# A change to a kernel

A Trainium2 kernel in raw Bass. Each change is traced through the code before it is run; then its result is given, and at the end why.

## The inputs

The reference program's inputs, by name, type and shape:

~~~text
x: float32 [3125, 256]
src: int32 [50000]
dst: int32 [50000]
L0_gnn_thetas: float32 [3, 256, 256]
L0_gnn_phis: float32 [3, 256, 256]
L0_gnn_gammas: float32 [3, 256]
L0_gnn_betas: float32 [3, 256]
L0_mix_wq: float32 [256, 256]
L0_mix_bq: float32 [256]
L0_mix_wk: float32 [256, 256]
L0_mix_bk: float32 [256]
L0_mix_wv: float32 [256, 256]
L0_mix_bv: float32 [256]
L0_mix_wo: float32 [256, 256]
L0_mix_bo: float32 [256]
L0_ffn_gamma: float32 [256]
L0_ffn_beta: float32 [256]
L0_ffn_Wr: float32 [256, 8]
L0_ffn_br: float32 [8]
L0_ffn_W1: float32 [8, 256, 512]
L0_ffn_b1: float32 [8, 512]
L0_ffn_W2: float32 [8, 512, 256]
L0_ffn_b2: float32 [8, 256]
~~~

## The kernel

This version passes the check below. Parts that the changes do not touch are left out, as marked.

~~~python
from contextlib import ExitStack
import numpy as np
import concourse.bass as bass
# ... lines 4 to 9 stand in the diff
ACT = mybir.ActivationFunctionType
AX_X = mybir.AxisListType.X
RMAX = bass.bass_isa.ReduceOp.max
P = 128
N = 3125
D = 256
H2 = D // P
NT = -(-N // P)
NP = NT * P
LAST = N - (NT - 1) * P
NE = 50000
EB = 125
NB = NE // EB
CB = 20
NC = NB // CB
SB = 10
NS = NB // SB
LAYERS = 3
# ... lines 28 to 35 stand in the diff
DH = D // HEADS
EXPERTS = 8
HID = 512
EPS = 1e-5
U = 5
def build(nc, t, out):
    ctx = ExitStack()
    with ctx:
        def sb(name, shape, dt=F32):
            return ctx.enter_context(nc.sbuf_tensor(name, shape, dt))
        phase_sems = []
        def sem(name):
            phase_sems.append(nc.alloc_semaphore(name=name))
            return phase_sems[-1]
# ... lines 50 to 54 left out
        def end_phase():
# ... lines 56 to 59 left out
                        pool.sem_clear(s)
# ... lines 61 to 67 stand in the diff
        lo_dram = dram("lo_dram", (NE,), F16)
# ... lines 69 to 74 stand in the diff
        a_rows = [dram(f"a_rows{l}", (ROWS, D)) for l in range(LAYERS)]
        def flat(ap):
            return ap.rearrange("p a b -> p (a b)")
        held = ctx.enter_context(nc.semaphore("held"))
        def hold(eng, semaphore, value):
            eng.wait_ge(semaphore, value)
            eng.sem_inc(held, 1)
        iota = sb("iota", [P, WIN], F16)
        iota_p = sb("iota_p", [P, 1])
        ident = sb("ident", [P, P])
        rowid = sb("rowid", [P, NT], I32)
# ... lines 86 to 94 stand in the diff
            return c2.enter_context(nc.sbuf_tensor(name, shape, dt))
        oh_hi = sb2("oh_hi", [EB, NB, NT], F16)
        dv_e = sb2("dv_e", [EB, NB])
        within = sb2("within", [P, NS, SB + 1, NT])
# ... lines 99 to 101 left out
        with ExitStack() as c1:
            def sb1(name, shape, dt=F32):
                return c1.enter_context(nc.sbuf_tensor(name, shape, dt))
# ... lines 105 to 127 left out
            bin_f = sb1("bin_f", [P, NT])
# ... lines 129 to 131 left out
            zbins = sb1("zbins", [P, BINS])
            picked = sb1("picked", [P, 4, BINS])
# ... lines 134 to 140 stand in the diff
                sem("bins_made"), sem("bins_summed"), sem("earlier_made"), sem("ranks_ready"))
            tq_i = sb1("tq_i", [P, 2, NT], I32)
            tq_f = sb1("tq_f", [P, 2, NT])
            idv = sb1("idv", [P, NT], I32)
# ... lines 145 to 152 stand in the diff
            small_i = sb1("small_i", [1, 2], I32)
            wf = sb1("wf", [1, P])
            loaded, loaded_x = sem("loaded"), sem("loaded_x")
            made = sem("made")
            dve1 = sem("dve1")
            turned, oh_ready, oh_used = sem("turned"), sem("oh_ready"), sem("oh_used")
# ... lines 159 to 165 stand in the diff
                @block.gpsimd
                def _(pool):
                    pool.iota(iota[:], [[1, WIN]], base=0, channel_multiplier=0,
                              allow_small_or_imprecise_dtypes=True).then_inc(made, 1)
# ... lines 170 to 182 left out
                    pool.wait_ge(made, 10)
                    pool.affine_select(out=upto[:], in_=upto[:], compare_op=ALU.is_gt, fill=0.0, base=0,
                                       pattern=[[1, P]], channel_multiplier=-1).then_inc(made, 1)
# ... lines 186 to 196 stand in the diff
                    r = "(g r e) -> r g e"
                    sp.dma_start(src_r[:], t["src"].rearrange(r, g=q4, r=100)).then_inc(loaded, 16)
                    sp.dma_start(dst_r[:], t["dst"].rearrange(r, g=q4, r=100)).then_inc(loaded, 16)
# ... lines 200 to 256 left out
                def _(dve):
                    count = [0]
                    def step(ins, made=None):
                        ins.then_inc(dve1, 1)
                        count[0] += 1
                        dve.wait_ge(dve1, count[0])
                        if made is not None:
                            dve.sem_inc(made, 1)
# ... lines 265 to 269 left out
                    step(dve.tensor_copy(lo_f[:], lo_i[:]), columns_made)
# ... lines 271 to 276 stand in the diff
                    step(dve.tensor_copy(hi_e[:], ps[1][0:EB, 0:NB]))
# ... lines 278 to 283 stand in the diff
                            dve.tensor_tensor(
                                oh_lo[i][:], iota[0:EB, 0:P].unsqueeze(1).broadcast_to([EB, CB, P]),
# ... lines 286 to 289 left out
                    step(dve.tensor_scalar(ge[:], node_f[:], float(MID), None, ALU.is_ge))
# ... lines 291 to 302 stand in the diff
                    step(ins)
# ... lines 304 to 317 left out
                    for g in range(-(-NT // 4)):
                        m = min(4, NT - 4 * g)
                        dve.wait_ge(ranks_ready, g + 1)
                        for h in range(4 * g, 4 * g + m):
                            ins = dve.tensor_tensor(picked[:, h % 4, :], ps[g][:, (h % 4) * BINS:(h % 4 + 1) * BINS],
# ... lines 323 to 329 left out
                    step(dve.tensor_copy(q_h[:], tq_f[:, 1, :]))
# ... lines 331 to 350 stand in the diff
                    step(dve.tensor_copy(small[:, 0:1], small_i[:, 1:2]))
# ... lines 352 to 360 stand in the diff
                return c3.enter_context(nc.sbuf_tensor(name, shape, dt))
# ... lines 362 to 377 left out
            tab_i = sb3("tab_i", [P, WIN], I32)
            gnum_i = sb3("gnum_i", [WIN // 4, 4], I32)
            gnum = sb3("gnum", [WIN // 4, 4])
            tcmp = sb3("tcmp", [WIN // 4, 4, NT - 1])
# ... lines 382 to 387 stand in the diff
            made2, dve2 = sem("made2"), sem("dve2")
# ... lines 389 to 392 left out
            win_done, win_read = sem("win_done"), sem("win_read")
# ... lines 394 to 401 left out
                    step(c, c % 2, c + 2 < NC, c + 3 < NC)
# ... lines 403 to 409 stand in the diff
                                       pattern=[[1, EB]], channel_multiplier=-1).then_inc(made2, 1)
                    pool.memset(pad_row[:], 0.0).then_inc(made2, 1)
                    pool.wait_ge(made2, 4)
                    pool.iota(pad_row[:, :, D:D + 1].bitcast(I32).rearrange("p a o -> p (a o)"), [[P, 2]], base=N,
                              channel_multiplier=1).then_inc(made2, 1)
# ... lines 415 to 421 left out
                def _(sp):
                    windows = sp.value_load(nwin[0:1, 0:1], min_val=1, max_val=NW)
                    with sp.Fori(0, windows) as w:
                        with sp.Fori(0, NC // 2) as j:
                            for i in range(2):
                                hold(sp, lot_ready, w * NC + 2 * j + i + 1)
                                sp.dma_start(lo_bc[i][:], lo_dram[bass.ds((2 * j + i) * (CB * EB), CB * EB)]
                                             .partition_broadcast(P)).then_inc(lo_loaded[i], 16)
                        hold(sp, table_made, w + 1)
                        sp.dma_start(table_dram[bass.ds(w, 1)].rearrange("o p g -> (o p) g"), tab_i[:]
# ... lines 432 to 438 stand in the diff
                        pe.wait_ge(lot_ready, cc + 3)
# ... lines 440 to 450 left out
                    def before(cc, c, i, qd):
                        pe.wait_ge(eq_masked, cc * QD + qd + 1)
                        for b in range(4 * qd, 4 * qd + 4):
                            r = ps[2 + 2 * i + b // 10][0:EB, (b % 10) * 2 * NT:(b % 10) * 2 * NT + NT]
                            rhs = oh_hi[:, bass.ds(c * CB + b, 1), :].rearrange("e a b -> e (a b)")
                            mm = pe.matmul(r, eqm[qd % 2][:, b % 4, :], rhs, start=False,
                                           stop=b % 10 == 9, skip_group_check=True)
# ... lines 458 to 463 stand in the diff
                            pairs(cc, i, 0)
# ... lines 465 to 485 left out
                        pe.matmul(ps[7][:, 0:WIN], zero2[:, 0:P], zero2[:, 0:WIN], start=True, stop=False,
                                  skip_group_check=True)
                        front(w * NC, 0, 0, lambda qd: None)
                        front(w * NC + 1, 1, 1, lambda qd: None)
# ... lines 490 to 495 stand in the diff
                    some = EXPERTS * NT // PADS
# ... lines 497 to 506 left out
                        def step(c, i, fronts, loads):
                            cc = w * NC + c
                            act.wait_ge(gq_ready, cc + 1)
                            for hb in range(2):
                                b0, b1 = (0, 12) if hb == 0 else (12, CB)
                                for b in range(b0, b1):
                                    ins = act.activation(far[hb][:, b - b0, :], iota[0:EB, 0:P], ACT.Abs,
                                                         bias=gq[i][:, b, 1:2], scale=-1.0)
                                ins.then_inc(far_ready, 1)
                                act.wait_ge(far_ready, cc * 2 + hb + 1)
                                act.wait_ge(hot_used, cc * CB + hot0 - 2 * CB + b1)
                                act.activation(ohq[i][:, b0:b1, :], far[hb][:, 0:b1 - b0, :], ACT.Relu, bias=1.0,
                                               scale=-1.0).then_inc(ohq_ready, 1)
                        chunk_steps(act, step)
                @block.vector
                def _(dve):
                    count = [0]
                    def step1(ins):
                        ins.then_inc(dve2, 1)
                        count[0] += 1
                        dve.wait_ge(dve2, count[0])
                    windows = dve.value_load(nwin[0:1, 0:1], min_val=1, max_val=NW)
                    dve.sem_inc(lot_ready, 2)
                    dve.sem_inc(r_read, 2)
                    dve.sem_inc(hot_used, hot0)
# ... lines 532 to 538 stand in the diff
                    with dve.Fori(0, windows) as w:
                        def one_hots(c, i):
                            cc = w * NC + c
                            for h in range(CB // SB):
                                one = bass.ds(c * (CB // SB) + h, 1)
                                ins = dve.scalar_tensor_tensor(
# ... lines 545 to 560 left out
                        def pick(cc, c, i):
                            dve.wait_ge(r_ready, cc + 1)
                            for hb in range(2):
                                c0 = bass.ds(c * CB + hb * (CB // 2), CB // 2)
                                ins = dve.tensor_tensor(
# ... lines 566 to 574 left out
                        def step(c, i, fronts, loads):
                            cc = w * NC + c
                            dve.wait_ge(gq_ready, cc + 1)
                            for qd in range(QD):
                                if fronts:
# ... lines 580 to 586 stand in the diff
                                one_hots(c + 3, 1 - i)
                            if fronts:
                                dve.wait_ge(ohq_ready, cc * 2 + 2)
                                pick(cc + 2, c + 2, i)
                        for c in range(3):
                            one_hots(c, c % 2)
                            if c < 2:
                                for qd in range(QD):
                                    mask(w * NC + c, qd)
# ... lines 596 to 602 stand in the diff
                        dve.wait_ge(table_chain, w * 2 + 1)
                        dve.tensor_reduce(tsum[:], tcmp[:], AX_X, ALU.add).then_inc(table_chain, 1)
                        dve.wait_ge(table_chain, w * 2 + 2)
# ... lines 606 to 611 stand in the diff
        c4 = ExitStack()
        ctx.callback(c4.close)
        def sb4(name, shape, dt=F32):
            return c4.enter_context(nc.sbuf_tensor(name, shape, dt))
        cR = ExitStack()
        ctx.callback(cR.close)
        def sbr(name, shape, dt=F32):
            return cR.enter_context(nc.sbuf_tensor(name, shape, dt, side="right"))
# ... lines 620 to 627 left out
        tab = sbr("tab", [P, WIN], I32)
# ... lines 629 to 634 stand in the diff
# ... lines 635 to 641 left out
        def flat(ap):
            return ap.rearrange("p a b -> p (a b)")
# ... lines 644 to 707 left out
        def sb5(name, shape, dt=F32):
            return c5.enter_context(nc.sbuf_tensor(name, shape, dt, side="right"))
        QC = 400
        NQ = NP // QC
# ... lines 712 to 723 left out
        q_pos = sb5("q_pos", [P, H2, QC])
# ... lines 725 to 733 stand in the diff
        var_ready, std_ready = sem("var_ready"), sem("std_ready")
        LOADS3 = 16 * (10 + 2 * LAYERS)
        with ExitStack() as c6:
            def sb6(name, shape, dt=F32):
                return c6.enter_context(nc.sbuf_tensor(name, shape, dt, side="right"))
# ... lines 739 to 864 left out
        class Attention:
# ... lines 866 to 971 left out
            def divide(self, dve, i, g, again):
                n = i * H2 + g
                dve.wait_ge(self.nd_ready, n + 1)
                if again:
                    dve.wait_ge(self.o_ready, i * H2)
                dve.tensor_scalar(den[:, g, :], ps[3 + 2 * g][:, 0:QC], 1e-6, None, ALU.add).then_inc(self.den_set, 1)
                dve.wait_ge(self.den_set, 2 * n + 1)
                dve.reciprocal(den[:, g, :], den[:, g, :]).then_inc(self.den_set, 1)
# ... lines 980 to 993 stand in the diff
            else:
                nodes = ProjectNodes(l, apply_norm)
            with nc.Block() as block:
                @block.tensor
                def _(pe):
# ... lines 999 to 1023 stand in the diff
                            bass.IndirectOffsetOnAxis(ap=tab[:, s:s + 1].bitcast(U32), axis=0)
                        ).then_inc(landed[s % K], 16)
                    pool.sem_inc(idx_set, 2 * FIXED)
                    with pool.Fori(0, windows) as w:
# ... lines 1028 to 1030 left out
                        with pool.Fori(done, steps) as c:
                            gc = w * (WIN // K) + c
                            for h in range(2):
# ... lines 1034 to 1037 left out
                                for k in range(HK):
# ... lines 1039 to 1041 left out
                                    ).then_inc(landed[h * HK + k], 16)
# ... lines 1043 to 1084 stand in the diff
                st = [sbr(f"st{k}", [P, D]) for k in range(U)]
# ... lines 1086 to 1138 left out
                    def step(ins):
                        ins.then_inc(dve5, 1)
                        count[0] += 1
                        dve.wait_ge(dve5, count[0])
# ... lines 1143 to 1212 left out
        def sb9(name, shape, dt=F32):
            return c9.enter_context(nc.sbuf_tensor(name, shape, dt, side="right"))
# ... lines 1215 to 1382 left out
                    def step(ins):
                        ins.then_inc(dve6, 1)
                        made[0] += 1
                        dve.wait_ge(dve6, made[0])
# ... lines 1387 to 1554 left out
                    def step(j, k):
                        load(j + 4, k)
# ... lines 1557 to 1570 left out
                    def step(j, k):
                        for i in range(2):
                            n = pool.value_load(before_i[0:1, i, bass.ds(j, 1)], min_val=0, max_val=JOBS)
                            hold(pool, added[i], n * 16 + 16 * SUMS[i])
                        hold(pool, y_done, j + 1)
                        pool.indirect_dma_start(
                            acc, bass.IndirectOffsetOnAxis(ap=yid[k][:].bitcast(U32), axis=0), yo[k][:], None,
                            compute_op=ALU.add).then_inc(added[k], 16)
# ... lines 1579 to 1623 left out
                    def step(j, k):
                        act.wait_ge(h_turned, j + 1)
                        past(act, y_ready, j - 1)
                        act.copy(flat(ht[k][:]), ps[4 + k][:, 0:HID]).then_inc(ht_ready, 1)
                        gelu(j + 2, k)
# ... lines 1629 to 1690 left out
~~~

## The check

Each version is built for the chip and then run in the instruction-level simulator with its race detector on. The run must end, and the outputs must be finite and agree with the reference within bounds. A version can fail by a data race, a semaphore race, a deadlock, NaN or inf, wrong values, a read of memory that it has not written, or a refusal by the build. The simulator fills memory that was never written with NaN and refuses most reads of bytes that still belong to an earlier tile.

## Change 1, to the kernel above

~~~diff
--- before.py
+++ after.py
@@ -4,6 +4,7 @@
 from concourse import mybir
 F32 = mybir.dt.float32
 F16 = mybir.dt.float16
+BF16 = mybir.dt.bfloat16
 I32 = mybir.dt.int32
 U32 = mybir.dt.uint32
 ALU = mybir.AluOpType
@@ -28,8 +29,14 @@
 MID = NP // 2
 ROWS = NP + 1
 K = 8
-WIN = 56 * K
-NW = -(-(NE + NE // P + 2 * NT) // WIN)
+WIN = 64 * K
+HU = 4
+KP = 8
+HOT = HU * P - 1
+HC0 = NT * KP
+HS = HC0 // K
+FIXED = 57
+NW = -(-(NE + NE // P + 2 * NT + HC0) // WIN)
 NEG = -3.0e38
 DEGCAP = 4095
 HEADS = 8
@@ -61,7 +68,8 @@
             for s in phase_sems:
                 nc.release_semaphore(s)
             phase_sems.clear()
-        ps = [ctx.enter_context(nc.psum_tensor(f"bank{i}", [P, 512], F32)) for i in range(8)]
+        banks = ctx.enter_context(nc.psum_tensor("bank", [P, 8 * 512], F32))
+        ps = [banks[:, i * 512:(i + 1) * 512] for i in range(8)]
         def dram(name, shape, dt=F32):
             return nc.dram_tensor(name, shape, dt).ap()
         x_perm = dram("x_perm", (NP, D + 1))
@@ -69,6 +77,7 @@
         key_dram = dram("key_dram", (P, NT))
         table_dram = dram("table_dram", (NW, P, WIN), I32)
         tile_dram = dram("tile_dram", (NW, WIN), I32)
+        hot_dram = dram("hot_dram", (NW, HC0, P), F16)
         XROW = D + 4
         xb_dram = dram("xb_dram", ((EXPERTS * NT + 1) * P, XROW))
         acc = dram("acc", (N + 2 * P, D))
@@ -86,9 +95,13 @@
         nodeid = sb("nodeid", [P, NT], I32)
         xin = sb("xin", [P, NT, D + 1])
         nwin = sb("nwin", [1, 1], I32)
-        nstep = sb("nstep", [1, P], I32)
+        nstep = sb("nstep", [1, NW], I32)
+        nloop = sb("nloop", [1, NW], I32)
+        gone = sb("gone", [1, NW], I32)
+        after = sb("after", [1, NW], I32)
         slotbase = sb("slotbase", [P, NT + 1])
         gam, bet = sb("gam", [P, H2]), sb("bet", [P, H2])
+        hot_on = sb("hot_on", [P, 1])
         c2 = ExitStack()
         ctx.callback(c2.close)
         def sb2(name, shape, dt=F32):
@@ -134,7 +147,22 @@
             nbase = sb1("nbase", [P, NT])
             deg = sb1("deg", [P, NT])
             warm = sb1("warm", [P, 1])
+            batch_top = sb1("batch_top", [100, q4])
+            batch_no = sb1("batch_no", [100, q4], I32)
+            batch_f = sb1("batch_f", [100, q4])
+            cold_from = sb1("cold_from", [P, 1])
+            cold_all = sb1("cold_all", [P, 1])
+            cold_at = sb1("cold_at", [1, 1])
+            blocks = sb1("blocks", [1, NS])
+            block_of = sb1("block_of", [1, 2])
+            where = sb1("where", [1, 2], I32)
+            lead = sb1("lead", [P, NT])
+            cold = sb1("cold", [P, NT])
+            cold_slots = sb1("cold_slots", [P, 1])
+            own_base = sb1("own_base", [P, NT])
+            cold_ready, cold_done = sem("cold_ready"), sem("cold_done")
             iota_i = sb1("iota_i", [P, NT], I32)
+            blocks_i = sb1("blocks_i", [1, NS], I32)
             node_f = sb1("node_f", [P, NT])
             rank = sb1("rank", [P, NT])
             bins_made, bins_summed, earlier_made, ranks_ready = (
@@ -145,8 +173,9 @@
             ge = sb1("ge", [P, NT])
             idf = sb1("idf", [P, NT])
             sel3 = sb1("sel3", [P, NT, NT])
-            tmax = sb1("tmax", [P, NT])
-            tmax_all = sb1("tmax_all", [P, NT])
+            sel4 = sb1("sel4", [P, NT, NT])
+            tmax = sb1("tmax", [P, 2, NT])
+            tmax_all = sb1("tmax_all", [P, 2, NT])
             zeros25 = sb1("zeros25", [P, NT])
             steps_f = sb1("steps_f", [1, P])
             small = sb1("small", [1, 4])
@@ -159,7 +188,7 @@
             hist_ready, hist_used = sem("hist_ready"), sem("hist_used")
             lo_stored = sem("lo_stored")
             tmax_ready, tmax_done = sem("tmax_ready"), sem("tmax_done")
-            n_consts = 16
+            n_consts = 19
             pad_cleared, lo_made = sem("pad_cleared"), sem("lo_made")
             columns_made = sem("columns_made")
             with nc.Block() as block:
@@ -186,11 +215,16 @@
                     pool.memset(not_first_c[:], 1.0).then_inc(made, 1)
                     pool.memset(zbins[:], 0.0).then_inc(made, 1)
                     pool.memset(chunk_sum[:], 0.0).then_inc(made, 1)
-                    pool.wait_ge(made, 14)
+                    pool.iota(batch_no[:], [[100, q4]], base=0, channel_multiplier=1).then_inc(made, 1)
+                    pool.iota(blocks_i[:], [[SB, NS]], base=SB, channel_multiplier=0).then_inc(made, 1)
+                    pool.memset(cold_from[:], -float(NB)).then_inc(made, 1)
+                    pool.wait_ge(made, 17)
                     pool.memset(not_first_c[:, :, 0:1], 0.0).then_inc(made, 1)
                     pool.memset(within[:, :, 0, :], 0.0).then_inc(made, 1)
+                    pool.wait_ge(cold_ready, 1)
+                    pool.partition_all_reduce(cold_all[:], cold_from[:], P, RMAX).then_inc(cold_done, 1)
                     pool.wait_ge(tmax_ready, 1)
-                    pool.partition_all_reduce(tmax_all[:], tmax[:], P, RMAX).then_inc(tmax_done, 1)
+                    pool.partition_all_reduce(flat(tmax_all[:]), flat(tmax[:]), P, RMAX).then_inc(tmax_done, 1)
                     pool.wait_ge(loaded_x, 32)
                 @block.sync
                 def _(sp):
@@ -271,6 +305,7 @@
                     step(dve.tensor_copy(hi_f[:], hi_i[:]), columns_made)
                     step(dve.tensor_scalar(dv_g[:], dst_r[:], float(MID), None, ALU.is_ge))
                     step(dve.scalar_tensor_tensor(dv_f[:], dst_r[:], float(MID), dv_g[:], ALU.subtract, ALU.add), columns_made)
+                    step(dve.tensor_reduce(batch_top[:], dv_f[:], AX_X, ALU.max))
                     dve.wait_ge(turned, 3)
                     dve.tensor_copy(lo_e[:], ps[0][0:EB, 0:NB])
                     dve.tensor_copy(dv_e[:], ps[2][0:EB, 0:NB])
@@ -278,6 +313,12 @@
                     dve.wait_ge(made, n_consts)
                     step(dve.tensor_tensor(oh_hi[:], iota[0:EB, 0:NT].unsqueeze(1).broadcast_to([EB, NB, NT]),
                                            hi_e[:].unsqueeze(2).broadcast_to([EB, NB, NT]), ALU.is_equal))
+                    step(dve.tensor_copy(batch_f[:], batch_no[:]))
+                    step(dve.tensor_scalar(batch_top[:], batch_top[:], float(HOT - MID), float(NB), ALU.is_lt, ALU.mult))
+                    step(dve.tensor_tensor(batch_f[:], batch_f[:], batch_top[:], ALU.add))
+                    step(dve.tensor_reduce(batch_top[:, 0:1], batch_f[:], AX_X, ALU.min))
+                    step(dve.tensor_scalar(cold_from[0:100, :], batch_top[:, 0:1], -1.0, -float(NB), ALU.mult, ALU.max))
+                    dve.sem_inc(cold_ready, 1)
                     with dve.Fori(0, NC // 2) as j:
                         for i in range(2):
                             dve.wait_ge(hist_used, 2 * j + i + 1)
@@ -291,12 +332,27 @@
                     step(dve.tensor_tensor(idf[:], node_f[:], ge[:], ALU.add))
                     step(dve.tensor_copy(idv[:], idf[:]))
                     dve.tensor_copy(xin[:, :, D:D + 1].bitcast(I32), idv[:].unsqueeze(2))
+                    dve.wait_ge(cold_done, 1)
+                    step(dve.tensor_scalar(cold_at[:], cold_all[0:1, :], -1.0, None, ALU.mult))
+                    dve.tensor_copy(blocks[:], blocks_i[:])
+                    step(dve.memset(block_of[:], 0.0))
+                    step(dve.tensor_scalar(blocks[:, 0:NS - 1], blocks[:, 0:NS - 1], cold_at[:, 0:1], None, ALU.is_le))
+                    step(dve.tensor_reduce(block_of[:, 0:1], blocks[:, 0:NS - 1], AX_X, ALU.add))
+                    step(dve.tensor_tensor(block_of[:, 1:2], block_of[:, 0:1], cold_at[:], ALU.add))
+                    step(dve.tensor_copy(where[:], block_of[:]))
                     dve.wait_ge(hist_used, NC + 2)
                     step(dve.tensor_copy(chunk_sum[:, :, 1:NS + 1], within[:, :, SB, :].rearrange("p s t -> p t s")))
                     step(dve.tensor_tensor_scan(flat(chunk_pre[:]), flat(not_first_c[:]), flat(chunk_sum[:]), 0.0,
                                                 ALU.mult, ALU.add))
                     dve.tensor_copy(deg[:], chunk_pre[:, :, NS])
-                    step(dve.tensor_scalar(bin_f[:], chunk_pre[:, :, NS], float(BINS - 1), None, ALU.min))
+                    block = dve.value_load(where[0:1, 0:1], min_val=0, max_val=NS - 1)
+                    entry = dve.value_load(where[0:1, 1:2], min_val=0, max_val=NS * (SB + 1) - 1)
+                    step(dve.tensor_tensor(lead[:], chunk_pre[:, :, bass.ds(block, 1)].rearrange("p t o -> p (t o)"),
+                                           within[:].rearrange("p s b t -> p (s b) t")[:, bass.ds(entry, 1), :]
+                                           .rearrange("p o t -> p (o t)"), ALU.add))
+                    step(dve.tensor_scalar(lead[:], lead[:], float(KP), None, ALU.min))
+                    step(dve.tensor_tensor(cold[:], deg[:], lead[:], ALU.subtract))
+                    step(dve.tensor_scalar(bin_f[:], cold[:], float(BINS - 1), None, ALU.min))
                     for h in range(NT):
                         ins = dve.tensor_scalar(bins[:, h % U, h // U, :], iota[:, 0:BINS], bin_f[:, h:h + 1], None,
                                                 ALU.is_equal)
@@ -331,20 +387,30 @@
                     shape = [P, NT, NT]
                     step(dve.tensor_tensor(sel3[:], iota[:, 0:NT].unsqueeze(2).broadcast_to(shape),
                                            tq_f[:, 0, :].unsqueeze(1).broadcast_to(shape), ALU.is_equal))
-                    step(dve.tensor_tensor(sel3[:], sel3[:], deg[:].unsqueeze(1).broadcast_to(shape), ALU.mult))
-                    step(dve.tensor_reduce(tmax[:], sel3[:], AX_X, ALU.max))
+                    for i, count_of in enumerate((cold, deg)):
+                        step(dve.tensor_tensor(sel4[:], sel3[:], count_of[:].unsqueeze(1).broadcast_to(shape), ALU.mult))
+                        step(dve.tensor_reduce(tmax[:, i, :], sel4[:], AX_X, ALU.max))
                     dve.sem_inc(tmax_ready, 1)
                     dve.wait_ge(tmax_done, 1)
+                    step(dve.tensor_reduce(cold_slots[:], tmax_all[:, 0, :], AX_X, ALU.add))
+                    step(dve.tensor_scalar(hot_on[:], cold_slots[:], float(WIN - HC0), None, ALU.is_le))
+                    step(dve.tensor_tensor(tmax_all[:, 0, :], tmax_all[:, 0, :], tmax_all[:, 1, :], ALU.subtract))
+                    step(dve.scalar_tensor_tensor(tmax_all[:, 0, :], tmax_all[:, 0, :], hot_on[:, 0:1], tmax_all[:, 1, :],
+                                                  ALU.mult, ALU.add))
                     step(dve.memset(slotbase[:, 0:1], 0.0))
-                    step(dve.tensor_tensor_scan(slotbase[:, 1:NT + 1], tmax_all[:], zeros25[:], 0.0, ALU.add, ALU.add))
+                    step(dve.tensor_tensor_scan(slotbase[:, 1:NT + 1], tmax_all[:, 0, :], zeros25[:], 0.0, ALU.add, ALU.add))
+                    step(dve.tensor_scalar(own_base[:], iota[:, 0:NT], 1.0, float(KP), ALU.add, ALU.mult))
+                    step(dve.scalar_tensor_tensor(own_base[:], own_base[:], hot_on[:, 0:1], slotbase[:, 0:NT], ALU.mult, ALU.add))
                     step(dve.tensor_tensor(sel3[:], iota[:, 0:NT].unsqueeze(1).broadcast_to(shape),
                                            tq_f[:, 0, :].unsqueeze(2).broadcast_to(shape), ALU.is_equal))
-                    step(dve.tensor_tensor(sel3[:], sel3[:], slotbase[:, 0:NT].unsqueeze(1).broadcast_to(shape), ALU.mult))
+                    step(dve.tensor_tensor(sel3[:], sel3[:], own_base[:].unsqueeze(1).broadcast_to(shape), ALU.mult))
                     step(dve.tensor_reduce(nbase[:], sel3[:], AX_X, ALU.add))
+                    step(dve.tensor_scalar(lead[:], lead[:], hot_on[:, 0:1], None, ALU.mult))
+                    step(dve.tensor_tensor(nbase[:], nbase[:], lead[:], ALU.subtract))
                     dve.tensor_tensor(chunk_base[:], chunk_pre[:, :, 0:NS].rearrange("p t s -> p s t"),
                                       nbase[:].unsqueeze(1).broadcast_to([P, NS, NT]), ALU.add)
                     spw = WIN // K
-                    step(dve.tensor_scalar(small[:, 0:1], slotbase[0:1, NT:NT + 1], float(K - 1), None, ALU.add))
+                    step(dve.tensor_scalar(small[:, 0:1], slotbase[0:1, NT:NT + 1], float(HC0 + K - 1), None, ALU.add))
                     step(dve.tensor_copy(small_i[:, 0:1], small[:, 0:1]))
                     step(dve.tensor_scalar(small_i[:, 1:2], small_i[:, 0:1], K.bit_length() - 1, None,
                                            ALU.logical_shift_right))
@@ -352,9 +418,17 @@
                     step(dve.tensor_scalar(steps_f[:], wf[:], small[:, 0:1], None, ALU.is_lt))
                     step(dve.tensor_reduce(small[:, 1:2], steps_f[:], AX_X, ALU.add))
                     step(dve.tensor_copy(nwin[:], small[:, 1:2]))
+                    step(dve.tensor_scalar(small[:, 1:2], small[:, 1:2], -1.0, None, ALU.add))
+                    step(dve.tensor_scalar(steps_f[:], wf[:], 1.0 / (WIN // K), 1.0, ALU.mult, ALU.add))
+                    step(dve.tensor_scalar(after[:], steps_f[:, 0:NW], small[:, 1:2], None, ALU.min))
+                    step(dve.tensor_scalar(gone[:], wf[:, 0:NW], float(-HS), 0.0, ALU.add, ALU.max))
+                    step(dve.memset(gone[:, 0:1], FIXED - HS))
                     step(dve.tensor_scalar(wf[:], wf[:], small[:, 0:1], -1.0, ALU.subtract, ALU.mult))
                     step(dve.tensor_scalar(wf[:], wf[:], 1.0, float(spw), ALU.max, ALU.min))
-                    step(dve.tensor_copy(nstep[:], wf[:]))
+                    step(dve.tensor_scalar(wf[:, 0:1], wf[:, 0:1], float(FIXED + 1), None, ALU.max))
+                    step(dve.tensor_copy(nstep[:], wf[:, 0:NW]))
+                    step(dve.tensor_scalar(wf[:, 0:1], wf[:, 0:1], -float(FIXED), None, ALU.add))
+                    step(dve.tensor_copy(nloop[:], wf[:, 0:NW]))
         end_phase()
         with ExitStack() as c3:
             def sb3(name, shape, dt=F32):
@@ -382,6 +456,17 @@
             tsum = sb3("tsum", [WIN // 4, 4])
             tof = sb3("tof", [WIN // 4, 4], I32)
             pad_row = sb3("pad_row", [P, 2, XROW])
+            code = sb3("code", [EB, WIN], F16)
+            own_col = sb3("own_col", [NT, NT])
+            tile_from = sb3("tile_from", [NT, 1])
+            begun = sb3("begun", [NT, WIN], F16)
+            ones_t = sb3("ones_t", [NT, EB], F16)
+            step_up = sb3("step_up", [P, 1])
+            hot_code = sb3("hot_code", [EB, HC0])
+            tab_h = sb3("tab_h", [P, HC0])
+            hot_t = sb3("hot_t", [HC0 // 2, 2, P], F16)
+            begun_made, tiles_counted, hot_made, hot_turned, hot_copied = (
+                sem(s) for s in ("begun_made", "tiles_counted", "hot_made", "hot_turned", "hot_copied"))
             pads_stored = sem("pads_stored")
             scattered = gsem("scattered")
             PADS = 5
@@ -403,7 +488,7 @@
             with nc.Block() as block:
                 @block.gpsimd
                 def _(pool):
-                    pool.iota(gnum_i[:], [[1, 4]], base=0, channel_multiplier=4).then_inc(made2, 1)
+                    pool.iota(gnum_i[:], [[1, 4]], base=-HC0, channel_multiplier=4).then_inc(made2, 1)
                     pool.memset(earlier[:], 1.0).then_inc(made2, 1)
                     pool.wait_ge(made2, 2)
                     pool.affine_select(out=earlier[:], in_=earlier[:], compare_op=ALU.is_gt, fill=0.0, base=0,
@@ -432,7 +517,10 @@
                                      ).then_inc(table_stored, 16)
                         sp.dma_start(tile_dram[bass.ds(w, 1)].rearrange("o (p g) -> (o p) g", g=4), tof[:]
                                      ).then_inc(table_stored, 16)
-                        hold(sp, table_stored, w * 32 + 32)
+                        hold(sp, hot_copied, w + 1)
+                        sp.dma_start(hot_dram[bass.ds(w, 1)].rearrange("o (j p) q -> p (o j) q", j=2), hot_t[:]
+                                     ).then_inc(table_stored, 16)
+                        hold(sp, table_stored, w * 48 + 48)
                 @block.tensor
                 def _(pe):
                     def look_up(cc, i):
@@ -458,6 +546,8 @@
                         if qd == QD - 1:
                             mm.then_inc(r_ready, 1)
                     windows = pe.value_load(nwin[0:1, 0:1], min_val=1, max_val=NW)
+                    pe.wait_ge(begun_made, 1)
+                    pe.matmul(ps[6][0:EB, 0:WIN], ones_t[:], begun[:], start=True, stop=True).then_inc(tiles_counted, 1)
                     with pe.Fori(0, windows) as w:
                         def front(cc, c, i, tables):
                             look_up(cc, i)
@@ -490,6 +580,11 @@
                         chunk_steps(pe, step)
                         pe.matmul(ps[7][:, 0:WIN], zero2[:, 0:P], zero2[:, 0:WIN], start=False, stop=True,
                                   skip_group_check=True).then_inc(win_done, 1)
+                        pe.wait_ge(hot_made, w + 1)
+                        half = HC0 // 2
+                        for j in range(2):
+                            mm = pe.transpose(ps[0][0:half, j * P:(j + 1) * P], tab_h[:, j * half:(j + 1) * half], ident[:])
+                        mm.then_inc(hot_turned, 1)
                 @block.scalar
                 def _(act):
                     act.wait_ge(made2, 5)
@@ -532,7 +627,22 @@
                     dve.memset(zero2[:], 0.0)
                     for i in range(2):
                         dve.tensor_copy(xw[i][:, :, 1, :], q_h[:].unsqueeze(1).broadcast_to([P, CB, NT]))
-                    dve.memset(wshift[:], 0.0)
+                    dve.memset(wshift[:], -float(HC0))
+                    dve.memset(ones_t[:], 1.0)
+                    step1(dve.tensor_tensor(own_col[:], slotbase[0:NT, 0:NT], ident[0:NT, 0:NT], ALU.mult))
+                    step1(dve.tensor_reduce(tile_from[:], own_col[:], AX_X, ALU.add))
+                    step1(dve.tensor_scalar(tile_from[:], tile_from[:], float(HC0), None, ALU.add))
+                    step1(dve.tensor_scalar(begun[:], iota[0:NT, :], tile_from[:, 0:1], None, ALU.is_ge))
+                    dve.sem_inc(begun_made, 1)
+                    step1(dve.tensor_scalar(step_up[:], hot_on[:], float(KP), None, ALU.mult))
+                    step1(dve.tensor_tensor(hot_code[:].rearrange("p (t k) -> p t k", k=KP),
+                                            iota[0:EB, 0:HC0].rearrange("p (t k) -> p t k", k=KP),
+                                            slotbase[0:EB, 0:NT].unsqueeze(2).broadcast_to([EB, NT, KP]), ALU.add))
+                    step1(dve.tensor_scalar(hot_code[:], hot_code[:], float(HC0 + 300), hot_on[0:EB, 0:1], ALU.add, ALU.mult))
+                    dve.wait_ge(tiles_counted, 1)
+                    step1(dve.scalar_tensor_tensor(code[:], ps[6][0:EB, 0:WIN], step_up[0:EB, 0:1], iota[0:EB, :],
+                                                   ALU.mult, ALU.add))
+                    step1(dve.tensor_scalar(code[:, 0:HC0], hot_code[:], -300.0, None, ALU.add))
                     dve.wait_ge(made2, 3)
                     step1(dve.tensor_copy(gnum[:], gnum_i[:]))
                     dve.sem_inc(win_read, 1)
@@ -580,7 +690,7 @@
                                     mask(cc + 2, qd)
                                 for b in range(4 * qd, 4 * qd + 4):
                                     dve.wait_ge(hot_used, cc * CB + b + 1 - RG + hot0)
-                                    dve.tensor_scalar(ohg[b % RG][:], iota[0:EB, :], gq[i][:, b, 0:1],
+                                    dve.tensor_scalar(ohg[b % RG][:], code[:], gq[i][:, b, 0:1],
                                                       dv_e[:, bass.ds(c * CB + b, 1)], ALU.is_equal, ALU.mult
                                                       ).then_inc(ohg_ready, 1)
                             if loads:
@@ -596,7 +706,10 @@
                                 pick(w * NC + c, c, c)
                         chunk_steps(dve, step)
                         dve.wait_ge(win_done, w + 1)
-                        dve.tensor_scalar(tab_i[:], ps[7][:, 0:WIN], float(MID), None, ALU.add).then_inc(win_read, 1)
+                        dve.tensor_scalar(tab_h[:], ps[7][:, 0:HC0], float(MID), float(HOT), ALU.add, ALU.min
+                                          ).then_inc(hot_made, 1)
+                        dve.tensor_scalar(tab_i[:], ps[7][:, 0:WIN], float(MID), None, ALU.add)
+                        dve.tensor_copy(code[:], iota[0:EB, :])
                         dve.tensor_tensor(tcmp[:], slotbase[0:WIN // 4, 1:NT].unsqueeze(1).broadcast_to([WIN // 4, 4, NT - 1]),
                                           gnum[:].unsqueeze(2).broadcast_to([WIN // 4, 4, NT - 1]),
                                           ALU.is_le).then_inc(table_chain, 1)
@@ -606,6 +719,11 @@
                         dve.tensor_scalar(wshift[:], wshift[:], float(WIN), None, ALU.add)
                         dve.tensor_scalar(gnum[:], gnum[:], float(WIN), None, ALU.add)
                         dve.tensor_scalar(tof[:], tsum[:], float(D), None, ALU.mult).then_inc(table_made, 1)
+                        dve.wait_ge(hot_turned, w + 1)
+                        dve.tensor_copy(hot_t[:].rearrange("p j q -> p (j q)"), ps[0][0:HC0 // 2, 0:2 * P]
+                                        ).then_inc(hot_copied, 1)
+                        dve.wait_ge(hot_copied, w + 1)
+                        dve.sem_inc(win_read, 1)
                         dve.wait_ge(table_made, w + 1)
         c2.close()
         end_phase()
@@ -629,6 +747,7 @@
         tiles_of = sbr("tiles_of", [1, WIN], I32)
         best = sbr("best", [P, NT * D])
         first_step = sbr("first_step", [1, P], I32)
+        iota_u = sbr("iota_u", [P, HU])
         issued = sbr("issued", [1, P], I32)
         def tile_loop(eng, body, last=None):
             for k in range(U):
@@ -725,9 +844,12 @@
         q_exp = sb5("q_exp", [P, H2, QC])
         den = sb5("den", [P, H2, QC])
         quot = sb5("quot", [P, H2, QC])
-        k_pos = [sb5(f"k_pos{k}", [P, D]) for k in range(U)]
-        k_exp = [sb5(f"k_exp{k}", [P, D]) for k in range(U)]
-        vf = [sb5(f"vf{k}", [P, H2, P + 1]) for k in range(U)]
+        shared_room = sb5("shared_room", [P, 2 * HU * KP * P // 2])
+        KV = 2 * D + H2 * (P + 1)
+        k_pos = [shared_room[:, k * KV:k * KV + D] for k in range(U)]
+        k_exp = [shared_room[:, k * KV + D:k * KV + 2 * D] for k in range(U)]
+        vf = [shared_room[:, k * KV + 2 * D:(k + 1) * KV].rearrange("p (g e) -> p g e", g=H2) for k in range(U)]
+        assert U * KV <= HU * KP * P
         loaded3, x_loaded, neg_made, neg_stored = sem("loaded3"), sem("x_loaded"), sem("neg_made"), sem("neg_stored")
         w_sub, w_turned, w_copied = sem("w_sub"), sem("w_turned"), sem("w_copied")
         dve3, norm_ready, x_turned, x_copied = sem("dve3"), sem("norm_ready"), sem("x_turned"), sem("x_copied")
@@ -980,14 +1102,35 @@
                 dve.wait_ge(self.den_set, 2 * n + 2)
                 dve.tensor_tensor(quot[:, g, :], ps[2 + 2 * g][:, 0:QC], den[:, g, :], ALU.mult
                                   ).then_inc(self.quot_ready, 1)
-        FIXED = 48
-        assert FIXED * K < -(-NE // P) and FIXED < WIN // K
-        ALONE = 16
-        assert ALONE + 4 * NQ < -(-NE // (P * K)) and ALONE + 4 * NQ < WIN // K
+        assert FIXED < WIN // K
+        DIVIDE0 = 12
+        def after_step(l):
+            if l == 0:
+                return [(None if i < DIVIDE0 or i >= DIVIDE0 + NQ else i - DIVIDE0, i - DIVIDE0 - NQ) for i in range(FIXED - HS)]
+            return [(None, i - 5) for i in range(FIXED - HS)]
         for l in range(LAYERS):
             first_set, tab_loaded, idx_set, used, win_over = (
                 sem(f"{s}_{l}") for s in ("first_set", "tab_loaded", "idx_set", "used", "win_over"))
             landed = [gsem(f"landed{k}_{l}") for k in range(K)]
+            rows_loaded, hi_made, mid_made, left1, left2, low_made = (
+                sem(f"{s}_{l}") for s in ("rows_loaded", "hi_made", "mid_made", "left1", "left2", "low_made"))
+            spread = [sem(f"spread{b}_{l}") for b in range(2)]
+            picked_made, hot_done, hot_best, hot_maxed = (
+                sem(f"{s}_{l}") for s in ("picked_made", "hot_done", "hot_best", "hot_maxed"))
+            cH = ExitStack()
+            cR.callback(cH.close)
+            def sbh(name, shape, dt=F32):
+                return cH.enter_context(nc.sbuf_tensor(f"{name}_{l}", shape, dt, side="right"))
+            hot_rows = sbh("hot_rows", [P, HU, D])
+            parts = [sbh(f"part{i}", [P, HU, D], BF16) for i in range(3)]
+            wanted = [sbh(f"wanted{b}", [P, KP * P], F16) for b in range(2)]
+            if l == 0:
+                half = HU * KP * P // 2
+                pick1 = [shared_room[:, b * half:(b + 1) * half].bitcast(BF16).rearrange("p (u q) -> p u q", u=HU)
+                         for b in range(2)]
+            else:
+                pick1 = [sbh(f"pick{b}", [P, HU, KP * P], BF16) for b in range(2)]
+            hot_max = sbh("hot_max", [P, D])
             if l == 0:
                 attention = Attention()
                 nodes = ProjectNodes(0, lambda n, k: nc.scalar.copy(xs[k][:], f_t[:, :, bass.ds(n * P, P)]))
@@ -999,25 +1142,63 @@
                     nodes.tensor(pe)
                     if l == 0:
                         attention.tensor(pe)
+                        pe.wait_ge(attention.o_read, 2 * NQ)
+                    pe.wait_ge(low_made, 1)
+                    for n in range(NT):
+                        b = n % 2
+                        pe.wait_ge(picked_made, n + 1)
+                        if n >= 2:
+                            pe.wait_ge(hot_best, n - 1)
+                        for k in range(KP):
+                            c0 = (b * KP + k) * D
+                            for u in range(HU):
+                                for i in range(3):
+                                    mm = pe.matmul(banks[:, c0:c0 + D], pick1[b][:, u, k * P:(k + 1) * P], parts[i][:, u, :],
+                                                   start=u == 0 and i == 0, stop=u == HU - 1 and i == 2,
+                                                   skip_group_check=True)
+                        mm.then_inc(hot_done, 1)
                 @block.scalar
                 def _(act):
+                    act.wait_ge(rows_loaded, 48)
+                    act.copy(parts[0][:], hot_rows[:]).then_inc(hi_made, 1)
+                    act.wait_ge(left1, 1)
+                    act.copy(parts[1][:], hot_rows[:]).then_inc(mid_made, 1)
+                    act.wait_ge(left2, 1)
+                    act.copy(parts[2][:], hot_rows[:]).then_inc(low_made, 1)
                     nodes.scalar(act)
                     if l == 0:
                         attention.scalar(act)
                 @block.sync
                 def _(sp):
+                    r = "(u p) d -> p u d"
+                    last = (HU - 1) * P
+                    sp.dma_start(hot_rows[:, 0:HU - 1, :], a_rows[l][0:last, :].rearrange(r, p=P)).then_inc(rows_loaded, 16)
+                    sp.dma_start(hot_rows[0:P - 1, HU - 1, :], a_rows[l][last:HOT, :]).then_inc(rows_loaded, 16)
+                    sp.dma_start(hot_rows[P - 1:P, HU - 1, :], a_rows[l][MID:MID + 1, :]).then_inc(rows_loaded, 16)
+                    def spread_tile(n):
+                        if n >= 2:
+                            sp.wait_ge(picked_made, n - 1)
+                        sp.dma_start(wanted[n % 2][:], hot_dram[0, n * KP:(n + 1) * KP, :].rearrange("k q -> (k q)")
+                                     .partition_broadcast(P)).then_inc(spread[n % 2], 16)
                     windows = sp.value_load(nwin[0:1, 0:1], min_val=1, max_val=NW)
+                    sp.wait_ge(win_over, 1)
+                    sp.dma_start(tab[:], table_dram[0]).then_inc(tab_loaded, 16)
+                    sp.dma_start(tiles_of[:], tile_dram[0:1]).then_inc(tab_loaded, 16)
+                    for n in range(NT):
+                        spread_tile(n)
                     with sp.Fori(0, windows) as w:
-                        hold(sp, win_over, w + 1)
-                        sp.dma_start(tab[:], table_dram[bass.ds(w, 1)].rearrange("o p g -> (o p) g")
+                        hold(sp, win_over, w + 2)
+                        nxt = sp.value_load(after[0:1, bass.ds(w, 1)], min_val=0, max_val=NW - 1)
+                        sp.dma_start(tab[:], table_dram[bass.ds(nxt, 1)].rearrange("o p g -> (o p) g")
                                      ).then_inc(tab_loaded, 16)
-                        sp.dma_start(tiles_of[:], tile_dram[bass.ds(w, 1)]).then_inc(tab_loaded, 16)
+                        sp.dma_start(tiles_of[:], tile_dram[bass.ds(nxt, 1)]).then_inc(tab_loaded, 16)
+                    hold(sp, tab_loaded, windows * 32 + 32)
                 @block.gpsimd
                 def _(pool):
                     windows = pool.value_load(nwin[0:1, 0:1], min_val=1, max_val=NW)
                     pool.wait_ge(first_set, 1)
                     pool.wait_ge(tab_loaded, 32)
-                    for s in range(FIXED * K):
+                    for s in range(HC0, FIXED * K):
                         pool.wait_ge(used, s + 1)
                         pool.indirect_dma_start(
                             ring[s % K][:], None, a_rows[l],
@@ -1043,42 +1224,74 @@
                 @block.vector
                 def _(dve):
                     windows = dve.value_load(nwin[0:1, 0:1], min_val=1, max_val=NW)
-                    def gather_step(w, c):
-                        gc = w * (WIN // K) + c
+                    def pick_rows(n):
+                        b = n % 2
+                        dve.wait_ge(spread[b], 16 * (n // 2 + 1))
+                        if n >= 2:
+                            dve.wait_ge(hot_done, n - 1)
+                        for u in range(HU):
+                            ins = dve.tensor_scalar(pick1[b][:, u, :], wanted[b][:], iota_u[:, u:u + 1], None, ALU.is_equal)
+                        ins.then_inc(picked_made, 1)
+                    def hot_tile(n):
+                        b = n % 2
+                        dve.wait_ge(hot_done, n + 1)
+                        dve.tensor_reduce(hot_max[:], banks[:, b * KP * D:(b + 1) * KP * D]
+                                          .rearrange("p (k f) -> p f k", f=D), AX_X, ALU.max).then_inc(hot_best, 1)
+                        if n + 2 < NT:
+                            pick_rows(n + 2)
+                        m = best[:, n * D:(n + 1) * D]
+                        dve.wait_ge(hot_best, n + 1)
+                        dve.tensor_tensor(m, m, hot_max[:], ALU.max).then_inc(hot_maxed, 1)
+                        dve.wait_ge(hot_maxed, n + 1)
+                    def gather_step(c, n):
                         _, offs = nc.values_load_multi_w_load_instructions(
                             tiles_of[0:1, bass.ds(c * K, K)], engines=[mybir.EngineType.DVE],
                             min_val=0, max_val=(NT - 1) * D)
                         for k in range(K):
                             m = best[:, bass.ds(offs[k], D)]
-                            dve.wait_ge(landed[k], gc * 16 + 16)
-                            dve.wait_ge(used, gc * K + K + k)
+                            dve.wait_ge(landed[k], n * 16 + 16)
+                            dve.wait_ge(used, n * K + HC0 + K + k)
                             dve.tensor_tensor(m, m, ring[k][:], ALU.max).then_inc(used, 1)
-                    dve.memset(first_step[:, 0:1], ALONE + 4 * NQ if l == 0 else 0)
                     dve.memset(first_step[:, 1:P], 0)
+                    dve.memset(first_step[:, 0:1], FIXED)
                     dve.memset(issued[:, 1:P], 0)
                     dve.memset(issued[:, 0:1], FIXED).then_inc(first_set, 1)
-                    dve.sem_inc(used, K)
+                    dve.sem_inc(used, K + HC0)
                     dve.sem_inc(win_over, 1)
-                    dve.wait_ge(first_set, 1)
-                    if l == 0:
-                        dve.wait_ge(tab_loaded, 32)
-                        with dve.Fori(0, ALONE) as c:
-                            gather_step(0, c)
-                        def chunk(i, again):
-                            for s in range(4):
-                                gather_step(0, ALONE + i * 4 + s)
-                                if s % 2 == 0:
-                                    attention.divide(dve, i, s // 2, again)
-                        chunk(0, False)
-                        with dve.Fori(1, NQ) as i:
-                            chunk(i, True)
+                    for u in range(HU):
+                        ins = dve.tensor_scalar(iota_u[:, u:u + 1], iota_p[:], float(u * P), None, ALU.add)
+                    ins.then_inc(first_set, 1)
+                    dve.wait_ge(first_set, 2)
+                    dve.wait_ge(hi_made, 1)
+                    dve.tensor_tensor(hot_rows[:], hot_rows[:], parts[0][:], ALU.subtract).then_inc(left1, 1)
+                    dve.wait_ge(mid_made, 1)
+                    dve.tensor_tensor(hot_rows[:], hot_rows[:], parts[1][:], ALU.subtract).then_inc(left2, 1)
+                    dve.wait_ge(tab_loaded, 32)
+                    plan = after_step(l)
+                    for i, (c, n) in enumerate(plan):
+                        if n in (-2, -1):
+                            if l == 0 and n == -2:
+                                dve.wait_ge(attention.kv_used, NT)
+                            pick_rows(n + 2)
+                        if 0 <= n < NT:
+                            hot_tile(n)
+                        gather_step(HS + i, i)
+                        if c is not None:
+                            for g in range(2):
+                                attention.divide(dve, c, g, c > 0)
                     with dve.Fori(0, windows) as w:
                         dve.wait_ge(tab_loaded, w * 32 + 32)
-                        steps = dve.value_load(nstep[0:1, bass.ds(w, 1)], min_val=1, max_val=WIN // K)
-                        done = dve.value_load(first_step[0:1, bass.ds(w, 1)], min_val=0, max_val=ALONE + 4 * NQ)
-                        with dve.Fori(done, steps) as c:
-                            gather_step(w, c)
+                        left = dve.value_load(nloop[0:1, bass.ds(w, 1)], min_val=1, max_val=WIN // K)
+                        done = dve.value_load(first_step[0:1, bass.ds(w, 1)], min_val=0, max_val=FIXED)
+                        past = dve.value_load(gone[0:1, bass.ds(w, 1)], min_val=0, max_val=NW * WIN // K)
+                        with dve.Fori(0, left) as c:
+                            at = nc.s_assert_within(done + c, 0, WIN // K - 1, skip_runtime_bounds_check_because=
+                                                    "left is the window's steps less those done")
+                            gather_step(at, past + c)
                         dve.sem_inc(win_over, 1)
+                    for n in range(max(0, plan[-1][1] + 1), NT):
+                        hot_tile(n)
+            cH.close()
             if l == 0:
                 c5.close()
                 agg_t = sb4("agg_t", [P, H2, NP])
~~~

### Trace

1. Hunks in order.
- Constants: WIN=512, HC0=200, HS=25, FIXED=57, HOT=511, NW=99. One PSUM tensor `banks`, viewed as `ps`. New `hot_dram`.
- First phase: `batch_*`, `cold_*`, `lead`, `own_base`; 3 more `made` increments; `tmax` doubled; `nloop`, `gone`, `after`.
- Table phase: `code`, `begun` through ps[6], `tab_h` transposed through ps[0] to `hot_t`; `table_stored` counts 48 a window.
- Attention: `k_pos`, `k_exp`, `vf` become slices of `shared_room`.
- Layer loop: hot rows in three BF16 parts, `pick1`, matmuls into all 8 banks, `hot_tile` on DVE, SP loads one window ahead.

2. `made`: three increments stand before `wait_ge(made, 17)` (14+3), then two more reach `n_consts`=19. `cold_from` gets -400 on all 128 partitions before DVE, past 19, writes 0:100. Every partition is written before `partition_all_reduce`. Pool waits `cold_ready` before `tmax_ready`; DVE raises them in that order and waits `cold_done` between them, so no cycle.

3. Are the prefix indices in range? `block` counts block ends ≤ `cold_at` among 39, so at most 39. `entry` = block + cold_at = 11·block + (cold_at − 10·block). For cold_at=0 it is 0; for 400, 39+400=439, and NS·(SB+1)=440. In range. `blocks` and `deg` are written without a wait, but each is followed by a waited step on the same engine before use. The Trainium skill gives VectorE a strict FIFO queue.

4. Do slots and codes agree? With hot on, edge p of a node in tile t gets `own_base - lead + p`, that is slotbase+8(t+1)−lead+p, and `wshift` of -200 moves it up by 200. For p<lead it lies in slotbase+200+8t+[0,8), which is `hot_code`. For p≥lead, column j=200+slotbase+q has t+1 tiles begun, so `code` is j+8(t+1). They match. The largest is about 712, exact in F16. With hot off, columns 0..199 hold -300, and the others plain iota. Empty hot columns become min(1600,511)=511.

5. Table phase order. PE waits `begun_made`, then writes 512 fp32 of ps[6], one bank. DVE reads it before its first `win_read` increment. `tab_h` is transposed into ps[0][0:100], 256 columns; DVE copies after `hot_turned` and raises `win_read` only after `hot_copied`, by which time the earlier ps[7] reads are finished too. The PE line that waits on `win_read` is left out. `hot_t` is stored after `hold(sp, hot_copied, w + 1)`, and SP holds 48w+48 before it loads the next window's `lo_bc`, so the next overwrite follows the store.

6. `shared_room`: KV=770, 5·770=3850 ≤ 4096 fp32 words. In layer 0 each `pick1` takes 2048 words, or 4096 BF16 = 4·1024. DVE waits `attention.kv_used` ≥ 25 before the first `pick_rows`. That orders the reuse, taking that counter as the release of the last k/v tile; its increment is left out.

7. Gather counters. DVE presets `used` to 208. Pool at s=200 needs 201 and at s=207 needs 208; s=208 needs 209, after the first max. Step n waits 8n+208+k, the same as 8·gc+8+k with gc=n+25. The plan runs n=0..31, the loop then starts at `gone`=32 with c=57; window 1 starts at 64−25=39, which follows n=38 at c=63. For window 0 `nstep` is at least 58, so at least one loop step.

8. Hot rows: 384 by three blocks, 127 rows 384..510, and a_rows[MID] at p=127, u=3, so every byte is written and index 511 is the pad row. ACT and DVE alternate on `hi_made`, `left1`, `mid_made`, `left2`, `low_made`. `wanted` reuse waits `picked_made` ≥ n−1; `pick1` reuse waits `hot_done` ≥ n−1; bank halves wait `hot_best` ≥ n−1. Eight 256-column outputs fill four banks. Two share a bank, but one group ends before the next starts, so cleared bits lose nothing. DVE's 2048-column PSUM read spans four banks; the Trainium skill says one instruction may read several.

9. Do `hot_tile` and `gather_step` collide on `best`? The reduce follows earlier gather maxes in the VectorE FIFO and is awaited by `hot_best`; the max is awaited by `hot_maxed`. Ordered.

10. Layer 0 plan: divides at i=12..19, picks 0 and 1 at i=18 and 19, tiles 0..11 at i=20..31, tiles 12..24 after the window loop. PE waits `o_read` ≥ 16, fed by divides that DVE issues before it waits `hot_done`. Layers 1 and 2: picks at i=3 and 4, tiles 0..24 at i=5..29, remainder empty.

11. Can SP block? It issues all 25 spreads before its window loop, and `spread_tile(16)` needs `picked_made` ≥ 15. By i=31 in layer 0 DVE has picked 0..13, count 14; pick 14 is inside `hot_tile(12)`, after the windows. With one window, DVE leaves the loop on `tab_loaded` 32 and goes on to tile 12. With two windows it waits for 64, which SP cannot issue: a hang. With hot on, cold slots are at most 312, so 512 columns suffice for one window. With hot off, at least 391+200 columns make two. So this depends on the edge list, which is not printed; the prefix of low indices is shaped for lists where hot turns on.

12. In layers 1 and 2 PE goes from `nodes.tensor(pe)` to the hot matmuls with no printed wait on the last evacuation by `nodes.scalar(act)`: `low_made` precedes it on ACT. The banks and any closing wait are in left-out lines, so this stays open without proof.

13. Right-side space: k/v buffers of 15400 bytes become 16384; hot tiles add about 15 KiB in layer 0 and 31 KiB after `c5.close()`. The total cannot be formed. `cH` closes before `c5`, in stack order.

14. Weighing: the counters, codes and reuse waits agree. The dangers are the two-window hang of layer 0 and the unseen drain of `nodes`. The riskiest new access is the hot matmuls over all banks, closed in layer 0 by `pe.wait_ge(attention.o_read, 2 * NQ)`. A pass is the likelier forecast, with the hang as the main alternative.

Verdict before the run: it passes the check (chance of passing: 62 in 100).

### Result

The version passed the check. It also gave the right result on a Trainium2 chip.

## Why change 1 passed

A near version failed with a semaphore race:

~~~text
SemaphoreRace: Pool (I-14771) clears semaphore 172:tab_loaded_0 from 64 to 0 but is not ordered after these increments of it, which may then land after it:
  SP (I-8212) (incremented it to 48)
  SP (I-8217) (incremented it to 64)
~~~

From that version to this one:

~~~diff
--- before.py
+++ after.py
@@ -1193,4 +1193,5 @@
                                      ).then_inc(tab_loaded, 16)
                         sp.dma_start(tiles_of[:], tile_dram[bass.ds(nxt, 1)]).then_inc(tab_loaded, 16)
+                    hold(sp, tab_loaded, windows * 32 + 32)
                 @block.gpsimd
                 def _(pool):
~~~

In the layer loop SP now loads `tab` and `tiles_of` once before its window loop and again inside every trip, after `hold(sp, win_over, w + 2)`. That is one pair more than there are windows, so `tab_loaded` ends at `windows * 32 + 32`. The vector engine waits only `dve.wait_ge(tab_loaded, w * 32 + 32)`, at most `windows * 32`. The last pair has no consumer, and this is the easiest place to break.

The line that keeps it right is `hold(sp, tab_loaded, windows * 32 + 32)`: SP waits for the full count, and `hold` then adds 1 to `held`, before SP leaves its block.

The near version lacks only that line. Its message names the two SP increments, to 48 and to 64, and Pool's clear of `tab_loaded_0` from 64 to 0. With one window the first pair gives 32 and the extra pair gives 48 and 64, so the blamed increments are the extra pair, and 64 fits one window in that run. The rule comes from the message: a clear must be ordered after every increment it wipes out. The Trainium skill adds that a DMA's data has landed only at the full count, so SP having issued the loads is not enough. The clear is `pool.sem_clear(s)` in `end_phase`; the lines just before it are left out.

The trace in hindsight. The pass was reached without the deciding place. Steps 7 and 11 count waits around the window loop, and step 11 notes that with one window the vector engine leaves on `tab_loaded` 32, but no step asks who waits for the extra pair that takes it to 64.

The pass settles, for the simulated input, the missing wait of step 12 and the space of step 13. Step 6 rested on the left-out increment of `kv_used`.

Step 11's two-window hang is still in the passing version (not run): `spread_tile(16)` needs `picked_made` 15, layer 0 reaches 14 before the window loop, and the second window waits for 64. The near run's 64 points to one window.

To carry over. When a loop on SP is changed to load one window ahead, compare the semaphore's final count with the highest value anyone waits for: the last prefetch has no consumer and needs its own wait before the semaphore is cleared.
